# A change to a kernel

A Trainium2 kernel in raw Bass. Each change is traced through the code before it is run; then its result is given, and at the end why.

## The reference

~~~python
import numpy as np
import jax
import jax.numpy as jnp
def _softmax(x, axis=-1):
    return jax.nn.softmax(x, axis=axis)
def _gelu(x):
    return jax.nn.gelu(x, approximate=True)
def _silu(x):
    return jax.nn.silu(x)
def _sigmoid(x):
    return jax.nn.sigmoid(x)
def _layernorm(x, axis=-1, eps=1e-05):
    m = jnp.mean(x, axis=axis, keepdims=True)
    v = jnp.var(x, axis=axis, keepdims=True)
    return (x - m) / jnp.sqrt(v + eps)
def _scatter_add(tgt, idx, src, axis=0):
    return tgt.at[idx].add(src)
def _segment_sum(src, seg, n):
    return jax.ops.segment_sum(src, seg, n)
kernel_name = 'mk_gnn_resnorm_d2_gnn_r64_06a3cc'
def setup_inputs(seed: int=0):
    np.random.seed(seed)
    _w = jnp.asarray
    def _rec_inputs():
        import jax
        import jax.numpy as jnp
        _gk = jax.random.key(seed)
        x = -0.0008691 + 1 * jax.random.normal(jax.random.fold_in(_gk, 1), (100000, 128), jnp.float32)
        src = jax.random.randint(jax.random.fold_in(_gk, 2), (25000,), 0, 100000, jnp.int32)
        dst = jnp.minimum((100000 * jax.random.uniform(jax.random.fold_in(_gk, 3), (25000,)) ** 2.0).astype(jnp.int32), 99999)
        _o = jnp.argsort(dst, stable=True)
        src = src[_o]
        dst = dst[_o]
        return (x, src, dst)
    x, src, dst = _rec_inputs()
    def _L0_gnn_setup():
        import jax, jax.numpy as jnp
        import numpy as np
        N_ATOMS = 10000
        N_EDGES = 10000
        IN_F = 128
        OUT_F = 128
        key = jax.random.key(seed)
        k1, k2, k3, k4, k5, k6 = jax.random.split(key, 6)
        atom_features = jax.random.normal(k1, (N_ATOMS, IN_F), dtype=jnp.float32)
        edge_indices = jax.random.randint(k2, (2, N_EDGES), 0, N_ATOMS, dtype=jnp.int64)
        bm_lim = 1.0 / np.sqrt(IN_F * 2)
        bu_lim = 1.0 / np.sqrt(IN_F + OUT_F)
        W_msg = jax.random.uniform(k3, (IN_F * 2, OUT_F), jnp.float32, -bm_lim, bm_lim)
        b_msg = jax.random.uniform(k4, (OUT_F,), jnp.float32, -bm_lim, bm_lim)
        W_upd = jax.random.uniform(k5, (IN_F + OUT_F, OUT_F), jnp.float32, -bu_lim, bu_lim)
        b_upd = jax.random.uniform(k6, (OUT_F,), jnp.float32, -bu_lim, bu_lim)
        return {'atom_features': atom_features, 'edge_indices': edge_indices, 'W_msg': W_msg, 'b_msg': b_msg, 'W_upd': W_upd, 'b_upd': b_upd}
    _L0_gnn_all = _L0_gnn_setup()
    _L0_gnn_in = {k: v for k, v in _L0_gnn_all.items() if k in ('W_msg', 'b_msg', 'W_upd', 'b_upd')}
    del _L0_gnn_all
    def _L1_gnn_setup():
        import jax, jax.numpy as jnp
        import numpy as np
        N = 50000
        E = 25000
        IN = 128
        OUT = 128
        H = 4
        HD = OUT // H
        key = jax.random.key(seed)
        k1, k2, k3, k4, k5 = jax.random.split(key, 5)
        x = jax.random.normal(k1, (N, IN), dtype=jnp.float32)
        edge_index = jax.random.randint(k2, (2, E), 0, N, dtype=jnp.int64)
        W = jax.random.normal(k3, (OUT, IN), dtype=jnp.float32) * (1.0 / np.sqrt(IN))
        att_src = jax.random.normal(k4, (1, H, HD), dtype=jnp.float32) * 0.1
        att_dst = jax.random.normal(k5, (1, H, HD), dtype=jnp.float32) * 0.1
        return {'x': x, 'edge_index': edge_index, 'W': W, 'att_src': att_src, 'att_dst': att_dst}
    _L1_gnn_all = _L1_gnn_setup()
    _L1_gnn_in = {k: v for k, v in _L1_gnn_all.items() if k in ('W', 'att_src', 'att_dst')}
    del _L1_gnn_all
    return {'x': x, 'src': src, 'dst': dst, 'L0_gnn_W_msg': _L0_gnn_in['W_msg'], 'L0_gnn_b_msg': _L0_gnn_in['b_msg'], 'L0_gnn_W_upd': _L0_gnn_in['W_upd'], 'L0_gnn_b_upd': _L0_gnn_in['b_upd'], 'L1_gnn_W': _L1_gnn_in['W'], 'L1_gnn_att_src': _L1_gnn_in['att_src'], 'L1_gnn_att_dst': _L1_gnn_in['att_dst']}
def reference(x, src, dst, L0_gnn_W_msg, L0_gnn_b_msg, L0_gnn_W_upd, L0_gnn_b_upd, L1_gnn_W, L1_gnn_att_src, L1_gnn_att_dst):
    import jax
    import jax.numpy as jnp
    def _L0_gnn_ref(atom_features, edge_indices, W_msg, b_msg, W_upd, b_upd):
        import jax, jax.numpy as jnp
        import numpy as np
        N_ATOMS = 10000
        N_EDGES = 10000
        IN_F = 128
        OUT_F = 128
        src, dst = (edge_indices[0], edge_indices[1])
        edge_in = jnp.concatenate([atom_features[src], atom_features[dst]], axis=-1)
        messages = edge_in @ W_msg + b_msg
        agg = jax.ops.segment_sum(messages, dst, num_segments=atom_features.shape[0])
        upd_in = jnp.concatenate([atom_features, agg], axis=-1)
        return upd_in @ W_upd + b_upd
    def _L1_gnn_ref(x, edge_index, W, att_src, att_dst):
        import jax, jax.numpy as jnp
        import numpy as np
        N = 50000
        E = 25000
        IN = 128
        OUT = 128
        H = 4
        HD = OUT // H
        n = x.shape[0]
        loops = jnp.arange(n, dtype=edge_index.dtype)
        ei = jnp.concatenate([edge_index, jnp.stack([loops, loops])], axis=1)
        src, dst = (ei[0], ei[1])
        h = (x @ W.T).reshape(n, H, HD)
        a_src = jnp.sum(h * att_src, axis=-1)
        a_dst = jnp.sum(h * att_dst, axis=-1)
        alpha = a_src[src] + a_dst[dst]
        alpha = jax.nn.leaky_relu(alpha, negative_slope=0.2)
        m = jax.ops.segment_max(alpha, dst, num_segments=n)
        e = jnp.exp(alpha - m[dst])
        s = jax.ops.segment_sum(e, dst, num_segments=n)
        e = e / s[dst]
        msg = h[src] * (e[:, :, None] + 1.0)
        out = jax.ops.segment_sum(msg, dst, num_segments=n)
        return out.reshape(n, -1)
    edge_index = jnp.stack([src, dst])
    x = _layernorm(x + _L0_gnn_ref(x, edge_index, L0_gnn_W_msg, L0_gnn_b_msg, L0_gnn_W_upd, L0_gnn_b_upd), axis=-1)
    x = _layernorm(x + _L1_gnn_ref(x, edge_index, L1_gnn_W, L1_gnn_att_src, L1_gnn_att_dst), axis=-1)
    return x
_drawn_inputs = setup_inputs
def setup_inputs(seed=0):
    import zlib
    import numpy as np
    out = dict(_drawn_inputs(seed))
    spreads = {}
    factors = {'L0_gnn_b_msg': 8.0, 'L1_gnn_att_dst': 4.43}
    for name, (base, spread) in spreads.items():
        noise = np.random.default_rng([zlib.crc32(name.encode()), seed]).standard_normal(out[name].shape)
        drawn = base * np.exp(spread * noise) if base else spread * noise
        out[name] = jnp.asarray(drawn.astype(out[name].dtype))
    for name, factor in factors.items():
        out[name] = (out[name] * factor).astype(out[name].dtype)
    return out
~~~

## The kernel

This version passes the check below. Parts that the changes do not touch are left out, as marked.

~~~python
from contextlib import ExitStack
import numpy as np
import concourse.bass as bass
from concourse import mybir
F32, BF16, I32 = mybir.dt.float32, mybir.dt.bfloat16, mybir.dt.int32
ALU = mybir.AluOpType
ACT = mybir.ActivationFunctionType
AX = mybir.AxisListType
P = 128
EPS = 1e-5
ROOT_EPS = EPS ** 0.5
SLOPE = 0.2
BIG = 1e30
# ... lines 14 to 21 left out
def build(nc, x, src, dst, w_msg, b_msg, w_upd, b_upd, w_att, att_src, att_dst, out, delta_table, src_rows, node_rows):
    N, D = x.shape
    E = src.shape[0]
    H, HD = att_src.shape[1], att_src.shape[2]
    T = -(-E // P)
    ST = 4
    NV = T // ST
# ... lines 29 to 35 stand in the diff
    LOOPS = NV // BODY
    A_PER, B_PER, C_PER = 1, 2, 1
# ... lines 38 to 40 left out
    assert D == P and T == NV * ST and NV == LOOPS * BODY + 1 and N == FULL * GROUP + TAIL * J
    assert NG - C1 == 4 and T * P - E < T
    EDGES_LAST = E - (P - 1) * T
    HA = D + H
# ... lines 45 to 55 left out
    with ExitStack() as ctx:
        def sb(name, shape, dt=F32):
            return ctx.enter_context(nc.sbuf_tensor(name, shape, dt))
        def sem(name):
            return ctx.enter_context(nc.semaphore(name))
        def sems(name, n):
# ... lines 62 to 67 stand in the diff
        dst_write = sb("dst_write", [P, T], I32)
        next_first = sb("next_first", [P, 1], I32)
        same = sb("same", [P, T])
        is_last = sb("is_last", [P, T])
        not_last = sb("not_last", [P, T])
        in_first = sb("in_first", [P, T])
        in_tail = sb("in_tail", [P, T])
        deg = sb("deg", [P, T])
        ones_t = sb("ones_t", [P, T])
        ends = sb("ends", [P, 2])
# ... lines 78 to 83 stand in the diff
        carry_from = sb("carry_from", [P, P])
        back_from = sb("back_from", [P, P])
        ident = sb("ident", [P, P])
        ones_f = sb("ones_f", [P, P])
        ones_b = sb("ones_b", [P, P], BF16)
        w_yz = sb("w_yz", [P, 2 * D])
        w_m1 = sb("w_m1", [P, D])
# ... lines 91 to 97 stand in the diff
        q_z = sb("q_z", [P, 2, 2])
        root_z = sb("root_z", [P, 2, 2])
# ... lines 100 to 105 left out
        e_t = sb("e_t", [P, 2, ST * D])
# ... lines 107 to 111 left out
        r_e = sb("r_e", [P, ST])
# ... lines 113 to 120 left out
        self_term, edge_term = delta, ring[:, 0:2, :]
# ... lines 122 to 146 left out
        carry_made, carry_ready, carry_done = sem("carry_made"), sem("carry_ready"), sem("carry_done")
        dst_landed = sems("dst_landed", 4)
        sums_made, e1_made, et_ready, e2_made = sem("sums_made"), sem("e1_made"), sem("et_ready"), sem("e2_made")
# ... lines 150 to 157 left out
        alpha_made, soft_dve, soft_pe, soft_act = sem("alpha_made"), sem("soft_dve"), sem("soft_pe"), sem("soft_act")
        own_weighted, weighted, summed = sem("own_weighted"), sem("weighted"), sem("summed")
        tail_made, tail_carry = sem("tail_made"), sem("tail_carry")
# ... lines 161 to 167 left out
        XT_BANK, YZ_BANK = 0, 2
# ... lines 169 to 190 left out
        def is_end(v):
            return isinstance(v, int) and v == NV - 1
# ... lines 193 to 195 left out
        def parts_of(g):
            return TAIL if isinstance(g[0], int) and g[0] == NG - 1 else P
        def dense_order(gs):
            return [(g, None if isinstance(g[0], int) and g[0] == 0 else before(g)) for g in gs]
# ... lines 200 to 207 stand in the diff
        @block.sync
        def _(sp):
# ... lines 210 to 214 left out
            sp.dma_start(b_rows, b_upd.rearrange("(a d) -> a d", a=1).to_broadcast([P, D])).then_inc(w_loaded, 16)
            sp.dma_start(bm_row, b_msg.rearrange("(a d) -> a d", a=1).to_broadcast([P, D])).then_inc(w_loaded, 16)
# ... lines 217 to 220 left out
            for a, b in ((0, 112), (112, P - 1)):
                sp.dma_start(src_i[a:b, :], src[a * T:b * T].rearrange("(p t) -> p t", t=T)).then_inc(src_loaded, 16)
                sp.dma_start(dst_i[a:b, :], dst[a * T:b * T].rearrange("(p t) -> p t", t=T)).then_inc(dst_loaded, 16)
            tail_edges = slice((P - 1) * T, E)
# ... lines 225 to 261 left out
            def step_a(v, i, s, gs, first):
                dense(gs)
                sp.wait_ge(ysrc_made, v + 1)
                sp.dma_start(src_rows[:, bass.ds(v * ST * D, ST * D)], y_src[:, s % 2, :]).then_inc(src_saved[s % 2], 16)
# ... lines 266 to 269 left out
            def zero_piece(piece):
                sp.dma_start(delta_zero[:, bass.ds(piece * ZW, ZW)], zeros).then_inc(zero_filled, 16)
# ... lines 272 to 277 left out
            def store_node(v, i, s):
                sp.wait_ge(x1_made, v + 1)
                sp.dma_start(node_rows[:, bass.ds(v * ST * D, ST * D)], node[:, s % 2, :]).then_inc(node_stored[s % 2], 16)
# ... lines 281 to 286 left out
            def load_ys(v, s):
                atleast(sp, y2_made, v - 1)
                sp.dma_start(ring[:, 2 + s % 2, :], src_rows[:, bass.ds(v * ST * D, ST * D)]).then_inc(xs_loaded[s % 2], 16)
# ... lines 290 to 302 left out
            def load_node(v, s):
                atleast(sp, total_made, v - 3)
                sp.dma_start(x_in[:, s % 4, :], node_rows[:, bass.ds(v * ST * D, ST * D)]).then_inc(node_loaded[s % 4], 16)
# ... lines 306 to 312 left out
        def _(pool):
# ... lines 314 to 325 left out
            pool.affine_select(out=head_mask, in_=head_mask, compare_op=ALU.is_ge, fill=0.0, base=0,
                               pattern=[[-HD, H]], channel_multiplier=1).then_inc(pool_const, 1)
            pool.wait_ge(pool_const, 6)
            pool.affine_select(out=head_mask, in_=head_mask, compare_op=ALU.is_ge, fill=0.0, base=HD - 1,
                               pattern=[[HD, H]], channel_multiplier=-1).then_inc(pool_const, 1)
# ... lines 331 to 374 left out
            for v in range(NV):
                k = v % 2
                if v >= 2:
                    pool.wait_ge(y2_made, v - 1)
                for j in range(ST):
# ... lines 380 to 386 stand in the diff
            for v in range(NV):
                k = v % 4
                pool.wait_ge(fin_made, v + 1)
                for j in range(ST):
                    pool.indirect_dma_start(out[:, :],
                                            bass.IndirectOffsetOnAxis(ap=dst_write[:, v * ST + j:v * ST + j + 1], axis=0),
# ... lines 393 to 397 left out
        def _(pe):
# ... lines 399 to 418 left out
            def transpose_x(g):
# ... lines 420 to 423 left out
                for j in range(J):
                    mm = pe.transpose(bank[:, XT_BANK, j * P:j * P + parts], x_in[0:parts, k, j * D:(j + 1) * D],
                                      ident[0:parts, 0:parts])
                mm.then_inc(xt_made, 1)
            def make_yz(g):
# ... lines 429 to 431 left out
                for half in range(2):
                    atleast(pe, out_ready, 2 * n + half - 1)
                    b = YZ_BANK + half
                    pe.matmul(bank[0:parts, b, :], ones_b[:, 0:parts], bias_yz[:, :], start=True, stop=True)
                    for j in range(2):
                        r = (2 * half + j) * P
                        mm = pe.matmul(bank[0:parts, b, j * 256:j * 256 + 256], x_t[:, k % 2, r:r + parts], w_yz[:, :],
                                       start=False, stop=True, skip_group_check=True)
                    mm.then_inc(yz_made, 1)
            def transpose4(b, buf):
# ... lines 442 to 455 stand in the diff
                transpose4(1, ring[:, s % 4, :]).then_inc(a1_made, 1)
            def a2(v, s):
                pe.wait_ge(at_ready, v + 1)
# ... lines 459 to 469 stand in the diff
                    transpose_x(g)
                a2(v, s)
# ... lines 472 to 478 left out
            def e1(v, i, s):
                pe.wait_ge(dst_landed[s % 4], 16 * ST * (i + 1 if s < 4 else i + 2))
                if isinstance(v, int) and v == 0:
                    pe.wait_ge(at_ready, NV)
                atleast(pe, et_ready, v)
                transpose4(1, ring[:, s % 4, :]).then_inc(e1_made, 1)
# ... lines 485 to 493 stand in the diff
                transpose4(4, node[:, k, :]).then_inc(e3_made, 1)
# ... lines 495 to 500 stand in the diff
                mm.then_inc(e4_made, 1)
            def step_b(v, i, s, gs, first):
# ... lines 503 to 506 left out
                if not first:
# ... lines 508 to 510 left out
                    transpose_x(g)
                    make_yz(done)
                if not is_end(v):
# ... lines 514 to 525 stand in the diff
            def soft_matmul(count, lhsT, rhs, region):
                pe.wait_ge(soft_dve, count)
                pe.matmul(region, lhsT, rhs, start=True, stop=True).then_inc(soft_pe, 1)
# ... lines 529 to 534 left out
            def c4(v, k):
                pe.wait_ge(yt_ready, v + 1)
                atleast(pe, h2_made, v - 1)
                if isinstance(v, int) and v == 0:
                    pe.wait_ge(soft_dve, SOFT_BACK1 + 1)
                for j in range(ST):
                    mm = pe.matmul(bank[:, 6 - 2 * k + j // 2, (j % 2) * HA:(j % 2 + 1) * HA], e_t[:, k, j * P:(j + 1) * P],
                                   w_ha[:, 0:HA], start=True, stop=True)
                mm.then_inc(c4_made, 1)
            def step_c(v, i, s, gs, first):
# ... lines 545 to 547 left out
                if not first:
# ... lines 549 to 554 left out
                if not first:
# ... lines 556 to 560 left out
            pe.wait_ge(h2_made, NV)
            soft_matmul(SOFT_MAX, ones_f[:, :], rest, bank[:, 1, :])
# ... lines 563 to 570 stand in the diff
                transpose4(s % 2, x_in[:, s % 4, :]).then_inc(d_t_made, 1)
            def d_h(v, s):
                pe.wait_ge(d_t_ready, v + 1)
                atleast(pe, parts_made, v - 1)
                for j in range(ST):
                    c = slice(j * P, (j + 1) * P)
                    mm = pe.matmul(bank[:, 2 + s % 2, c], e_t[:, s % 2, c], w_h[:, :], start=True, stop=True)
                mm.then_inc(d_h_made, 1)
# ... lines 579 to 581 left out
            def total_terms(v, s):
# ... lines 583 to 585 left out
                pe.matmul(bank[:, b, :], ident[:, :], edge_term[:, s % 2, :], start=False, stop=True).then_inc(total_made, 1)
            def step_d(v, i, s, gs, first):
                if not is_end(v):
                    d_transpose(v + 1, i, s + 1)
                total_x1(v, s)
# ... lines 591 to 600 stand in the diff
            def mean_square(out1, in_, squares_to):
                return nc.scalar.activation(squares_to, in_, ACT.Square, scale=float(D) ** -0.5, accum_out=out1)
            def dense_stats(g):
                n, u, k = g
                parts = parts_of(g)
                for half in range(2):
                    act.wait_ge(yz_made, 2 * n + half + 1)
                    for j in range(2):
                        last = mean_square(q_z[0:parts, half, j:j + 1], bank[0:parts, YZ_BANK + half, j * 256:j * 256 + 256],
                                           squares[0:parts, half, j, :])
                    last.then_inc(stats_done, 1)
                    act.wait_ge(stats_done, 2 * n + half + 1)
                    atleast(act, s_made, 2 * n + half - 1)
                    nc.scalar.activation(root_z[0:parts, half, :], q_z[0:parts, half, :], ACT.Sqrt,
                                         bias=eps_col[0:parts, 1:2]).then_inc(root_done, 1)
            def keep_a1(v, k):
                act.wait_ge(a1_made, v + 1)
                atleast(act, a2_made, v - 1)
                nc.scalar.copy(e_t[:, k, :], bank[:, 1, :]).then_inc(at_ready, 1)
            def keep_ysrc(v, i, s):
# ... lines 621 to 623 left out
                nc.scalar.copy(y_src[:, s % 2, :], bank[:, b, :]).then_inc(ysrc_made, 1)
# ... lines 625 to 633 left out
            def keep_e1(v, k):
# ... lines 635 to 638 left out
                nc.scalar.copy(e_t[:, k, :], bank[:, 1, :]).then_inc(et_ready, 1)
            def keep_e3(v):
                act.wait_ge(e3_made, v + 1)
                atleast(act, e4_made, v)
                nc.scalar.copy(x1_t[:, :], bank[:, 4, :]).then_inc(x1t_ready, 1)
            def edge_squares(v, k, made, used, done):
                act.wait_ge(made, v + 1)
                atleast(act, used, v)
                for j in range(ST):
                    last = mean_square(ms_e[:, j:j + 1], y_e[:, k, j * D:(j + 1) * D], squares_e[:, j, :])
                last.then_inc(ms_made, 1)
                act.wait_ge(ms_made, v + 1 if done is sq_done else v + 1 + NV)
                nc.scalar.activation(root_e[:, :], ms_e[:, :], ACT.Sqrt, bias=eps_col[:, 1:2]).then_inc(done, 1)
# ... lines 652 to 665 left out
            def keep_c3(v, k):
                act.wait_ge(c3_made, v + 1)
                atleast(act, c4_made, v - 1)
                nc.scalar.copy(e_t[:, k, :], bank[:, 1, :]).then_inc(yt_ready, 1)
            def step_c(v, i, s, gs, first):
                order = dense_order(gs)
                if not first:
# ... lines 673 to 677 left out
            dense_stats(LAST_GROUP)
            keep_c3(NV - 1, (NV - 1) % 2)
# ... lines 680 to 685 stand in the diff
                nc.scalar.copy(e_t[:, s % 2, :], bank[:, s % 2, :]).then_inc(d_t_ready, 1)
            def root(v, s):
                act.wait_ge(mv_made, v + 1)
                atleast(act, rstd_made, v - 1)
                nc.scalar.activation(root_o[:, s % 2, :], mv[:, s % 2, :, 1], ACT.Sqrt, bias=eps_col[:, 0:1]
                                     ).then_inc(root_o_done, 1)
            def finish(v, i, s):
                act.wait_ge(norm_ready, v + 1)
                atleast(act, out_scattered[s % 4], 16 * ST * i)
                for j in range(ST):
                    c = slice(j * D, (j + 1) * D)
                    last = nc.scalar.activation(out_st[:, s % 4, c], bank[:, 4 + s % 4, c], ACT.Identity,
                                                bias=shift[:, s % 2, j:j + 1], scale=rstd[:, s % 2, j:j + 1])
                last.then_inc(fin_made, 1)
# ... lines 700 to 709 stand in the diff
            finish(NV - 2, (NV - 2) // 4, NV - 2)
            root(NV - 1, NV - 1)
            finish(NV - 1, (NV - 1) // 4, NV - 1)
        @block.vector
        def _(dve):
            v_ = nc.vector
            chain = {"setup": 0, "masks": 0, "soft": 0}
            def mask_step(ins):
                chain["masks"] += 1
                ins.then_inc(masks_chain, 1)
                dve.wait_ge(masks_chain, chain["masks"])
            def centre(out_, in_, k):
                mask_step(v_.tensor_reduce(means[:, k:k + 1], in_, AX.X, ALU.add))
                mask_step(v_.tensor_scalar(means[:, k:k + 1], means[:, k:k + 1], 1.0 / D, None, ALU.mult))
                return v_.tensor_scalar(out_, in_, means[:, k:k + 1], None, ALU.subtract)
            def make_masks():
                dve.wait_ge(dst_loaded, 64)
                v_.memset(same[:, 0:1], 0.0)
# ... lines 728 to 741 left out
                v_.tensor_tensor_scan(deg[:, :], same[:, :], ones_t[:, :], 0.0, ALU.mult, ALU.add).then_inc(masks_made, 1)
                dve.wait_ge(masks_made, 1)
            def make_weights():
# ... lines 745 to 766 left out
                mask_step(v_.tensor_tensor(tr[3], tr[3], junk[:, :], ALU.add))
# ... lines 768 to 770 left out
                v_.tensor_scalar(w_m1[:, :], bank[:, 2, 0:P], ROOT_EPS, None, ALU.mult)
                v_.tensor_scalar(w_yc[:, D:2 * D], bank[:, 2, P:2 * P], ROOT_EPS, None, ALU.mult)
                for w in (w_yz, w_yc):
# ... lines 774 to 778 left out
                mask_step(v_.tensor_scalar(part[:, 2 * D:3 * D], bank[:, 2, 2 * P:3 * P], ROOT_EPS, None, ALU.mult))
                mask_step(v_.tensor_copy(piece, bias_f))
                mask_step(v_.tensor_scalar(acc_b, piece, ident[:, 0:1], None, ALU.mult))
                mask_step(v_.tensor_tensor(bias_rest, bias_f, piece, ALU.subtract))
                mask_step(v_.tensor_copy(piece, bias_rest))
# ... lines 784 to 791 stand in the diff
                last.then_inc(weights_ready, 1)
            def keep_xt(g):
# ... lines 794 to 800 left out
            def finish_dense(g):
# ... lines 802 to 804 left out
                for half in range(2):
                    m = 2 * n + half + 1
                    dve.wait_ge(root_done, m)
                    v_.reciprocal(s_z[0:parts, half, :], root_z[0:parts, half, :]).then_inc(s_made, 1)
# ... lines 809 to 813 left out
            def scan_tile(v, s, j):
                t = v * ST + j
                got = bank[:, 5 + 2 * (s % 2), j * D:(j + 1) * D]
                if isinstance(t, int) and t == 0:
                    v_.tensor_copy(rows[:, 0, :], got).then_inc(scanned, 1)
                    return
                dve.wait_ge(scanned, t)
                v_.scalar_tensor_tensor(rows[:, bass.ds(t, 1), :].rearrange("p a d -> p (a d)"),
                                        rows[:, bass.ds(t - 1, 1), :].rearrange("p a d -> p (a d)"),
                                        same[:, bass.ds(t, 1)], got, ALU.mult, ALU.add).then_inc(scanned, 1)
            def step_a(v, i, s, gs, first):
# ... lines 825 to 831 left out
                    if done is not None:
                        finish_dense(done)
# ... lines 834 to 841 stand in the diff
            def col(buf, t):
# ... lines 843 to 848 stand in the diff
                for j in range(ST):
                    t = v * ST + j
                    last = v_.scalar_tensor_tensor(delta[:, k, j * D:(j + 1) * D], carry_row[:, :], col(in_first, t), row(t),
                                                   ALU.mult, ALU.add)
                last.then_inc(sums_made, 1)
            def make_delta(v, s):
                k = s % 2
                dve.wait_ge(sums_made, v + 1)
                dve.wait_ge(e2_made, v + 1)
                for j in range(ST):
                    c = slice(j * D, (j + 1) * D)
                    last = v_.scalar_tensor_tensor(delta[:, k, c], bank[:, 6 + j // 2, (j % 2) * 2 * D + D:(j % 2 + 1) * 2 * D],
                                                   col(deg, v * ST + j), delta[:, k, c], ALU.mult, ALU.add)
                last.then_inc(delta_made, 1)
# ... lines 863 to 869 left out
            def make_x1(v, k, stored):
                dve.wait_ge(sq_done, v + 1)
                v_.reciprocal(r_e[:, :], root_e[:, :]).then_inc(r_made, 1)
# ... lines 873 to 875 left out
                for j in range(ST):
                    c = slice(j * D, (j + 1) * D)
                    last = v_.tensor_scalar(node[:, k, c], y_e[:, k, c], r_e[:, j:j + 1], None, ALU.mult)
                last.then_inc(x1_made, 1)
# ... lines 880 to 916 left out
            def back_scan(buf, first_value):
                for h in range(H):
                    last = v_.tensor_tensor_scan(buf[:, h, ::-1], not_last[:, ::-1], buf[:, h, ::-1], 0.0, ALU.mult, ALU.add)
                return last
            def add_carry(buf, mask, op=ALU.add):
                for h in range(H):
                    last = v_.scalar_tensor_tensor(buf[:, h, :], mask[:, :], carry4[:, h:h + 1], buf[:, h, :], ALU.mult, op)
# ... lines 924 to 935 left out
            v_.tensor_scalar(pen_last, is_last[:, :], BIG, -BIG, ALU.mult, ALU.add)
            v_.tensor_scalar(pen_same, same[:, :], BIG, -BIG, ALU.mult, ALU.add)
            soft(v_.tensor_scalar(pen_first, in_first[:, :], BIG, -BIG, ALU.mult, ALU.add))
            soft(v_.tensor_tensor(heads(hE), heads(hC), pen_last.rearrange("p (u t) -> p u t", u=1).to_broadcast([P, H, T]),
                                  ALU.add))
            def make_y2(v, i, s):
# ... lines 942 to 945 left out
                v_.tensor_tensor(y_e[:, s % 2, :], ring[:, s % 2, :], ring[:, 2 + s % 2, :], ALU.add).then_inc(y2_made, 1)
            def make_r2(v):
                dve.wait_ge(sq2_done, v + 1)
                atleast(dve, h2_made, v)
                v_.reciprocal(r_e[:, :], root_e[:, :]).then_inc(r2_made, 1)
            def keep_h2(v, k):
                dve.wait_ge(r2_made, v + 1)
# ... lines 953 to 959 stand in the diff
                                            r_e[:, 2 * b:2 * b + 2].rearrange("p (u j) -> p u j", u=1
                                                                              ).to_broadcast([P, H, 2]), ALU.mult)
                last.then_inc(h2_made, 1)
            def alpha_add(v):
                now = bass.ds(v * ST, ST)
                dve.wait_ge(h2_made, v + 1)
                v_.tensor_tensor(hD[:, :, now], edge_a[:, :, now], hA[:, :, now], ALU.add).then_inc(alpha_made, 1)
            def alpha_leaky(v):
                now = bass.ds(v * ST, ST)
# ... lines 969 to 971 left out
            def alpha_max(v):
                now = bass.ds(v * ST, ST)
                dve.wait_ge(alpha_made, 3 * v + 2)
                v_.tensor_tensor(hE[:, :, now], hE[:, :, now], hD[:, :, now], ALU.max).then_inc(alpha_made, 1)
            def step_c(v, i, s, gs, first):
# ... lines 977 to 1005 left out
            for h in range(H):
                last = v_.tensor_tensor_scan(hB[:, h, :], pen_same, hE[:, h, :], -BIG, ALU.add, ALU.max)
            soft(last)
            for h in range(H):
                last = v_.tensor_scalar(rest[:, h * P:(h + 1) * P], ident[:, :], hB[:, h, T - 1:T], None, ALU.mult)
            soft(last, wait=False)
            assert chain["soft"] == SOFT_MAX
            v_.tensor_scalar(junk[:, :], back_from[:, :], BIG, -BIG, ALU.mult, ALU.add).then_inc(masks_chain, 1)
# ... lines 1014 to 1019 left out
            for h in range(H):
                last = v_.scalar_tensor_tensor(hE[:, h, :], pen_first, carry4[:, h:h + 1], hB[:, h, :], ALU.add, ALU.max)
# ... lines 1022 to 1033 left out
            dve.wait_ge(soft_act, 1)
            for h in range(H):
                last = v_.tensor_tensor_scan(hA[:, h, :], same[:, :], hB[:, h, :], 0.0, ALU.mult, ALU.add)
            soft(last, wait=False)
# ... lines 1038 to 1041 left out
            soft(add_carry(hA, in_first))
            dve.wait_ge(soft_act, 2)
            soft(v_.scalar_tensor_tensor(heads(hD), heads(hA), TINY, heads(hC), ALU.max, ALU.add))
# ... lines 1045 to 1050 left out
            soft(v_.tensor_copy(carry4[:, :], bank[:, 6, 0:H]))
            soft(add_carry(hA, in_tail))
# ... lines 1053 to 1068 stand in the diff
            def edge_sum(v, s):
                k = s % 2
# ... lines 1071 to 1077 stand in the diff
                dve.wait_ge(d_h_made, v + 1)
                hd = bank[:, 2 + k, :].rearrange("p (j h c) -> p j h c", h=H, c=HD)
                w = hC[:, :, bass.ds(v * ST, ST)].rearrange("p h (j u) -> p j h u", u=1).to_broadcast([P, ST, H, HD])
                v_.tensor_tensor(self_term[:, k, :].rearrange("p (j h c) -> p j h c", h=H, c=HD), hd, w, ALU.mult
                                 ).then_inc(parts_made, 1)
            def norms(v, s):
                k = s % 2
                dve.wait_ge(total_made, v + 1)
                atleast(dve, norm_ready, v - 1)
                for j in range(ST):
                    last = v_.bn_stats(bn6[:, k, j, :], bank[:, 4 + s % 4, j * D:(j + 1) * D])
                last.then_inc(stats_made, 1)
                dve.wait_ge(stats_made, v + 1)
                v_.tensor_tensor(mv[:, k, :, 0], bn6[:, k, :, 1], bn6[:, k, :, 4], ALU.add)
                v_.tensor_tensor(cv_sum[:, :], bn6[:, k, :, 2], bn6[:, k, :, 5], ALU.add)
                v_.tensor_tensor(m_diff[:, :], bn6[:, k, :, 1], bn6[:, k, :, 4], ALU.subtract).then_inc(diff_made, 1)
                dve.wait_ge(diff_made, v + 1)
                v_.scalar_tensor_tensor(m_sq[:, :], m_diff[:, :], 0.25, m_diff[:, :], ALU.mult, ALU.mult).then_inc(m_sq_made, 1)
                dve.wait_ge(m_sq_made, v + 1)
                v_.scalar_tensor_tensor(mv[:, k, :, 1], cv_sum[:, :], 1.0 / D, m_sq[:, :], ALU.mult, ALU.add
                                        ).then_inc(mv_made, 1)
            def scales(v, s):
                k = s % 2
                dve.wait_ge(root_o_done, v + 1)
                atleast(dve, fin_made, v - 1)
                v_.reciprocal(rstd[:, k, :], root_o[:, k, :]).then_inc(rstd_made, 1)
                dve.wait_ge(rstd_made, v + 1)
                v_.scalar_tensor_tensor(shift[:, k, :], mv[:, k, :, 0], -0.5, rstd[:, k, :], ALU.mult, ALU.mult
# ... lines 1106 to 1116 stand in the diff
            scales(NV - 1, NV - 1)
_INS = ["x", "src", "dst", "L0_gnn_W_msg", "L0_gnn_b_msg", "L0_gnn_W_upd", "L0_gnn_b_upd", "L1_gnn_W", "L1_gnn_att_src",
# ... lines 1119 to 1137 left out
~~~

## The check

Each version is built for the chip and then run in the instruction-level simulator with its race detector on. The run must end, and the outputs must be finite and agree with the reference within bounds. A version can fail by a data race, a semaphore race, a deadlock, NaN or inf, wrong values, a read of memory that it has not written, or a refusal by the build. The simulator fills memory that was never written with NaN and refuses most reads of bytes that still belong to an earlier tile. The race detector takes semaphore waits and drains, with what follows from them, as order. Queue order serves between TensorE's matmuls and transposes, except in the row-tile case below; on another engine it does not order a compute instruction's write after an earlier compute instruction's read, whatever the distance. It also counts as data races, when nothing orders them, two engines on one PSUM bank and 32-partition quadrant, reads included; two matmuls from different row tiles of one tiling mode into one bank and quadrant; and two Pool instructions in which different Q7 cores both read or both write the same 16 partitions, the cores being counted from each operand's start partition. A wait on an engine's compute instruction covers its earlier compute instructions. Most reads of SBUF or PSUM bytes last written under another tensor's name are refused, padding included.

## Change 1, to the kernel above

~~~diff
--- before.py
+++ after.py
@@ -29,7 +29,8 @@
     J = 4
     GROUP = P * J
     FULL = N // GROUP
-    SUMF = HD // 2
+    SUMF = HD // 4
+    OWN = 4 * SUMF
     TAIL = (N - FULL * GROUP) // J
     NG = FULL + 1
     BODY = 4
@@ -62,6 +63,7 @@
             return [sem(f"{name}{k}") for k in range(n)]
         bank = ctx.enter_context(nc.psum_tensor("bank", [P, 8, 512], F32))
         rows = sb("rows", [P, T, D])
+        features = rows[:, :, :].rearrange("p t d -> p (t d)").rearrange("p (d t) -> p d t", t=T)
         src_i = sb("src_i", [P, T], I32)
         dst_i = sb("dst_i", [P, T], I32)
         dst_read = sb("dst_read", [P, T], I32)
@@ -78,6 +80,7 @@
         heads_all = sb("heads_all", [P, 8 * H, T])
         node_a = heads_all[:, 0:2 * H, :]
         edge_a, hA, hB, hC, hD, hE = [heads_all[:, k * H:(k + 1) * H, :] for k in range(2, 8)]
+        same_rep = heads_all[:, H:H + SUMF, :]
         carry4 = sb("carry4", [P, H])
         carry_row = sb("carry_row", [P, D])
         carry_deg = sb("carry_deg", [P, 1])
@@ -91,7 +94,7 @@
         w_yc = sb("w_yc", [P, 2 * D])
         w_ha = sb("w_ha", [P, D + 2 * H])
         w_h, w_a = w_ha[:, 0:D], w_ha[:, D:D + 2 * H]
-        bias_yz, bias_ym, bias_yc = [sb(name, [P, 4 * D], BF16) for name in ("bias_yz", "bias_ym", "bias_yc")]
+        bias_yz, bias_y, bias_c = [sb(name, [P, 4 * D], BF16) for name in ("bias_yz", "bias_y", "bias_c")]
         x_in = sb("x_in", [P, 4, J * D])
         x_t = sb("x_t", [P, 2, J * D])
         out_st = sb("out_st", [P, 4, J * D])
@@ -200,8 +203,8 @@
         def fills(v, i, s):
             return v // 2 + 1 if isinstance(v, int) else i * (BODY // 2) + s // 2 + 1
         def weight_features(eng, f):
-            r = rows[:, :, f:f + SUMF]
-            w = hE[:, f // HD, :].rearrange("p (t u) -> p t u", u=1).to_broadcast([P, T, SUMF])
+            r = features[:, f:f + SUMF, :]
+            w = hE[:, f // HD, :].rearrange("p (u t) -> p u t", u=1).to_broadcast([P, SUMF, T])
             return eng.tensor_tensor(r, r, w, ALU.mult)
         LAST_GROUP = (NG - 1, NG // 4 - 1, 3)
         block = ctx.enter_context(nc.Block())
@@ -380,7 +383,7 @@
                     gather(delta_table[:, :], src_i, v * ST + j, tile_of(ring, k, j), ds_landed[k])
             pool.wait_ge(soft_dve, SOFT_W)
             pool.wait_ge(h2_made, NV)
-            for f in range(SUMF, D, SUMF):
+            for f in range(OWN, D, SUMF):
                 weight_features(pool, f).then_inc(weighted, 1)
             for k in range(4):
                 pool.wait_ge(out_stored[k], 16 * (NG // 4))
@@ -442,14 +445,6 @@
                 for j in range(ST):
                     mm = pe.transpose(bank[:, b, j * P:(j + 1) * P], buf[:, j * D:(j + 1) * D], ident[:, :])
                 return mm
-            def product_pairs(b, buf, w, bias):
-                for half in range(2):
-                    pe.matmul(bank[:, b + half, :], ones_b[:, :], bias[:, :], start=True, stop=True)
-                    for j in range(2):
-                        r = (2 * half + j) * P
-                        mm = pe.matmul(bank[:, b + half, j * 2 * D:(j + 1) * 2 * D], buf[:, r:r + P], w[:, :],
-                                       start=False, stop=True, skip_group_check=True)
-                return mm
             def a1(v, i, s):
                 pe.wait_ge(src_landed[s % 4], 16 * ST * (i + 1 if s < 4 else i + 2))
                 atleast(pe, at_ready, v)
@@ -459,11 +454,13 @@
                 atleast(pe, ysrc_made, v - 1)
                 atleast(pe, scanned, v * ST - ST)
                 b = 4 + 2 * (s % 2)
-                pe.matmul(bank[:, b, :], ones_b[:, :], bias_ym[:, :], start=True, stop=True)
+                pe.matmul(bank[:, b, :], ones_b[:, :], bias_y[:, :], start=True, stop=True)
+                pe.matmul(bank[:, b + 1, :], ones_b[:, :], bias_c[:, :], start=True, stop=True)
                 for j in range(ST):
                     c = slice(j * P, (j + 1) * P)
                     pe.matmul(bank[:, b, c], e_t[:, s % 2, c], w_yz[:, 0:D], start=False, stop=True, skip_group_check=True)
-                    mm = pe.matmul(bank[:, b + 1, c], e_t[:, s % 2, c], w_m1[:, :], start=True, stop=True)
+                    mm = pe.matmul(bank[:, b + 1, c], e_t[:, s % 2, c], w_m1[:, :], start=False, stop=True,
+                                   skip_group_check=True)
                 mm.then_inc(a2_made, 1)
             def step_a(v, i, s, gs, first):
                 for g, done in dense_order(gs):
@@ -485,9 +482,15 @@
             def e2(v, s):
                 pe.wait_ge(et_ready, v + 1)
                 atleast(pe, y_made, v)
-                if isinstance(v, int) and v == 0:
-                    pe.wait_ge(carry_done, 1)
-                product_pairs(6, e_t[:, s % 2, :], w_yc, bias_yc).then_inc(e2_made, 1)
+                for half in range(2):
+                    for j in range(2):
+                        t = (2 * half + j) * P
+                        pe.matmul(bank[:, 6 + half, j * 2 * D:(j + 1) * 2 * D], e_t[:, s % 2, t:t + P], w_yc[:, :],
+                                  start=True, stop=True)
+                    mm = pe.matmul(bank[:, 6 + half, :].rearrange("p (j c) -> p j c", j=2)[:, :, 0:D], ones_b[:, :],
+                                   bias_y[:, 0:2 * D].rearrange("p (j c) -> p j c", j=2),
+                                   start=False, stop=True, skip_group_check=True)
+                mm.then_inc(e2_made, 1)
             def e3(v, k):
                 pe.wait_ge(x1_made, v + 1)
                 atleast(pe, x1t_ready, v)
@@ -495,6 +498,8 @@
             def e4(v):
                 pe.wait_ge(x1t_ready, v + 1)
                 atleast(pe, a_kept, v)
+                if isinstance(v, int) and v == 0:
+                    pe.wait_ge(carry_done, 1)
                 for j in range(ST):
                     mm = pe.matmul(bank[:, 5, 2 * H * j:2 * H * (j + 1)], x1_t[:, j * P:(j + 1) * P], w_a[:, :],
                                    start=True, stop=True)
@@ -514,12 +519,12 @@
                     e1(v + 1, i, s + 1)
                 if not first:
                     e4(v - 1)
+            e1(0, 0, 0)
             pe.wait_ge(scanned, T)
             pe.wait_ge(ysrc_made, NV)
             pe.wait_ge(carry_ready, 1)
-            pe.matmul(bank[:, 7, 0:D], carry_from[:, :], rows[:, T - 1, :], start=True, stop=True)
-            pe.matmul(bank[:, 7, D:D + 1], carry_from[:, :], deg[:, T - 1:T], start=True, stop=True).then_inc(carry_made, 1)
-            e1(0, 0, 0)
+            pe.matmul(bank[:, 5, 0:D], carry_from[:, :], rows[:, T - 1, :], start=True, stop=True)
+            pe.matmul(bank[:, 5, D:D + 1], carry_from[:, :], deg[:, T - 1:T], start=True, stop=True).then_inc(carry_made, 1)
             over_steps(pe, B0, B_PER, step_b)
             e3(NV - 1, (NV - 1) % 2)
             e4(NV - 1)
@@ -563,8 +568,10 @@
             soft_matmul(SOFT_BACK2, back_from[:, :], hA[:, :, 0], bank[:, 4, 0:H])
             soft_matmul(SOFT_SUM, carry_from[:, :], hA[:, :, T - 1], bank[:, 5, 0:H])
             soft_matmul(SOFT_BACK3, back_from[:, :], hA[:, :, 0], bank[:, 6, 0:H])
-            pe.wait_ge(summed, H * HD // SUMF)
-            pe.matmul(bank[:, 7, 0:D], carry_from[:, :], rows[:, T - 1, :], start=True, stop=True).then_inc(tail_made, 1)
+            def tail_sums():
+                pe.wait_ge(summed, H * HD // SUMF)
+                pe.matmul(bank[:, 7, 0:D], carry_from[:, :], features[:, :, T - 1], start=True, stop=True).then_inc(tail_made, 1)
+                pe.wait_ge(tail_carry, 1)
             def d_transpose(v, i, s):
                 pe.wait_ge(node_loaded[s % 4], 16 * (i + 1 if s < 4 else i + 2))
                 atleast(pe, d_t_ready, v - 1)
@@ -591,10 +598,10 @@
                 if not is_end(v):
                     d_h(v + 1, s + 1)
                 total_terms(v, s)
-            pe.wait_ge(tail_carry, 1)
             pe.wait_ge(soft_dve, SOFT_W)
             d_transpose(0, 0, 0)
             d_h(0, 0)
+            tail_sums()
             over_steps(pe, A0, 0, step_d)
         @block.scalar
         def _(act):
@@ -680,6 +687,8 @@
             act.wait_ge(soft_dve, SOFT_EXP)
             nc.scalar.activation(hB[:, :, :], hB[:, :, :], ACT.Exp).then_inc(soft_act, 1)
             nc.scalar.activation(hC[:, :, :], hC[:, :, :], ACT.Exp).then_inc(soft_act, 1)
+            nc.scalar.copy(same_rep, same[:, :].rearrange("p (u t) -> p u t", u=1).to_broadcast([P, SUMF, T])
+                           ).then_inc(soft_act, 1)
             def d_keep_t(v, s):
                 act.wait_ge(d_t_made, v + 1)
                 atleast(act, d_h_made, v - 1)
@@ -700,10 +709,15 @@
             def step_d(v, i, s, gs, first):
                 if not is_end(v):
                     d_keep_t(v + 1, s + 1)
-                if not isinstance(v, int) or v >= 2:
+                if isinstance(v, int) and v < 3:
+                    if v > 0:
+                        finish(v - 1, 0, v - 1)
+                    if v < 2:
+                        root(v, v)
+                    return
+                if not isinstance(v, int) or v > 3:
                     finish(v - 2, i if s >= 2 else i - 1, s + 2)
-                if not first:
-                    root(v - 1, s + 1)
+                root(v - 1, s + 1)
             act.wait_ge(c4_made, NV)
             d_keep_t(0, 0)
             over_steps(act, A0, 0, step_d)
@@ -784,8 +798,8 @@
                 mask_step(v_.scalar_tensor_tensor(acc_b, piece, ident[:, 1:2], acc_b, ALU.mult, ALU.add))
                 mask_step(v_.tensor_tensor(bias_f, bias_rest, piece, ALU.subtract))
                 mask_step(v_.scalar_tensor_tensor(acc_b, bias_f, ident[:, 2:3], acc_b, ALU.mult, ALU.add))
-                for bias, k in ((bias_yz, 1), (bias_ym, 0), (bias_yc, 2)):
-                    for c, m in ((0, 0), (1, k)):
+                for bias, blocks in ((bias_yz, (0, 1)), (bias_y, (0, 0)), (bias_c, (2, 2))):
+                    for c, m in enumerate(blocks):
                         last = v_.tensor_copy(bias[:, :].rearrange("p (a c) -> p a c", a=2)[:, :, c * D:(c + 1) * D],
                                               acc_b[:, m * D:(m + 1) * D].rearrange("p (u d) -> p u d", u=1
                                                                                     ).to_broadcast([P, 2, D]))
@@ -834,8 +848,8 @@
             make_weights()
             over_steps(dve, A0, A_PER, step_a)
             dve.wait_ge(carry_made, 1)
-            v_.tensor_copy(carry_deg[:, :], bank[:, 7, D:D + 1])
-            mask_step(v_.tensor_copy(carry_row[:, :], bank[:, 7, 0:D]))
+            v_.tensor_copy(carry_deg[:, :], bank[:, 5, D:D + 1])
+            mask_step(v_.tensor_copy(carry_row[:, :], bank[:, 5, 0:D]))
             v_.scalar_tensor_tensor(deg[:, :], in_first[:, :], carry_deg[:, :], deg[:, :], ALU.mult, ALU.add
                                     ).then_inc(carry_done, 1)
             dve.wait_ge(carry_done, 1)
@@ -843,6 +857,8 @@
                 return buf[:, bass.ds(t, 1)]
             def row(t):
                 return rows[:, bass.ds(t, 1), :].rearrange("p a d -> p (a d)")
+            def feature_row(t):
+                return features[:, :, bass.ds(t, 1)].rearrange("p d a -> p (d a)")
             def make_sums(v, i, s):
                 k = s % 2
                 atleast(dve, delta_written[k], 16 * ST * (fills(v, i, s) - 1))
@@ -953,7 +969,7 @@
                 dve.wait_ge(c4_made, v + 1)
                 for j in range(ST):
                     b, c0 = 6 - 2 * k + j // 2, (j % 2) * HA
-                    v_.tensor_scalar(row(v * ST + j), bank[:, b, c0:c0 + D], r_e[:, j:j + 1], None, ALU.mult)
+                    v_.tensor_scalar(feature_row(v * ST + j), bank[:, b, c0:c0 + D], r_e[:, j:j + 1], None, ALU.mult)
                 for b in range(2):
                     last = v_.tensor_tensor(edge_a[:, :, bass.ds(v * ST + 2 * b, 2)],
                                             bank[:, 6 - 2 * k + b, 0:2 * HA].rearrange("p (j c) -> p c j", j=2)[:, D:HA, :],
@@ -1053,16 +1069,18 @@
             soft(v_.tensor_tensor(heads(hE), heads(hB), heads(hA), ALU.mult))
             soft(v_.tensor_scalar(heads(hE), heads(hE), 1.0, None, ALU.add))
             assert chain["soft"] == SOFT_W
-            weight_features(v_, 0).then_inc(own_weighted, 1)
+            for f in range(0, OWN, SUMF):
+                weight_features(v_, f).then_inc(own_weighted, 1)
             soft(v_.tensor_tensor(heads(hC), heads(hC), heads(hA), ALU.mult))
             soft(v_.tensor_scalar(heads(hC), heads(hC), 1.0, None, ALU.add))
-            dve.wait_ge(own_weighted, 1)
+            dve.wait_ge(own_weighted, OWN // SUMF)
+            dve.wait_ge(soft_act, 3)
             for f in range(0, D, SUMF):
-                if f > 0:
-                    dve.wait_ge(weighted, f // SUMF)
-                for d in range(f, f + SUMF):
-                    last = v_.tensor_tensor_scan(rows[:, :, d], same[:, :], rows[:, :, d], 0.0, ALU.mult, ALU.add)
-                last.then_inc(summed, 1)
+                if f >= OWN:
+                    dve.wait_ge(weighted, (f - OWN) // SUMF + 1)
+                r = features[:, f:f + SUMF, :].rearrange("p d t -> p (d t)")
+                v_.tensor_tensor_scan(r, same_rep.rearrange("p d t -> p (d t)"), r, 0.0, ALU.mult, ALU.add
+                                      ).then_inc(summed, 1)
             dve.wait_ge(tail_made, 1)
             v_.tensor_copy(carry_row[:, :], bank[:, 7, 0:D]).then_inc(tail_carry, 1)
             dve.wait_ge(tail_carry, 1)
@@ -1071,7 +1089,7 @@
                 atleast(dve, total_made, v - 1)
                 for j in range(ST):
                     t = v * ST + j
-                    v_.scalar_tensor_tensor(edge_term[:, k, j * D:(j + 1) * D], carry_row[:, :], col(in_first, t), row(t),
+                    v_.scalar_tensor_tensor(edge_term[:, k, j * D:(j + 1) * D], carry_row[:, :], col(in_first, t), feature_row(t),
                                             ALU.mult, ALU.add)
             def self_part(v, s):
                 k = s % 2
@@ -1106,11 +1124,17 @@
                                         ).then_inc(norm_ready, 1)
             def step_d(v, i, s, gs, first):
                 edge_sum(v, s)
-                if not isinstance(v, int) or v >= 2:
+                if isinstance(v, int) and v < 3:
+                    if v > 0:
+                        scales(v - 1, v - 1)
+                    self_part(v, s)
+                    if v < 2:
+                        norms(v, v)
+                    return
+                if not isinstance(v, int) or v > 3:
                     scales(v - 2, s + 2)
                 self_part(v, s)
-                if not first:
-                    norms(v - 1, s + 3)
+                norms(v - 1, s + 3)
             over_steps(dve, A0, 0, step_d)
             scales(NV - 2, NV - 2)
             norms(NV - 1, NV - 1)
~~~

### Trace

1. Hunks in order.
- Constants: `SUMF = HD // 4` (8), `OWN` = 32. `features`: the bytes of `rows` as [P, 128, 196]. `same_rep`: heads 4..11 of `heads_all`.
- `bias_ym, bias_yc` become `bias_y, bias_c`.
- `weight_features` works on `features`; Pool starts at `OWN`.
- `product_pairs` is removed. `a2` puts a bias in bank b+1. `e2` is rewritten over banks 6, 7; its `carry_done` wait goes to `e4`.
- `e1(0)` moves before the carry matmuls, which go to bank 5.
- `tail_sums` moves after `d_h(0, 0)`.
- ScalarE fills `same_rep`, `soft_act` third increment. `step_d` on ScalarE and VectorE runs its first trips earlier.
- Bias building, carry copies from bank 5, `feature_row`, feature-wise scans.

2. Sizes: E = 25000, T = 196, NV = 49, LOOPS = 12. Pool runs f = 32, 40, ..., 120: 12 increments of `weighted`. The VectorE waits are `(f - OWN) // SUMF + 1`: 1 at f = 32, 12 at f = 120. `own_weighted` gets 4, and 4 is awaited. `summed` gets 16, and `H * HD // SUMF` is 16. The counts agree.

3. Does the joined scan leak from one feature into the next? Eight features lie end to end, 196 elements each. At each start the multiplier is `same[:, 0]`, which `v_.memset(same[:, 0:1], 0.0)` makes zero, so state is 0*prev + r. It resets properly.

4. Does `same_rep` trample live data? Heads 4..7 are the upper half of `node_a`, 8..11 are `edge_a`; `hA` begins at 12. `alpha_add` reads `edge_a` in phase C. The copy follows `act.wait_ge(soft_dve, SOFT_EXP)`, after the VectorE work counted there, and printed lines past SOFT_EXP use only hA to hE, `same`, and the masks. Where the `pen_` buffers lie is left out, but their printed uses precede the exponentials. VectorE waits `soft_act` 3 before reading.

5. Is the layout switch of `rows` ordered? `keep_h2` writes `feature_row(t)`, strided columns that overlap many old rows. The last old readers are in `make_sums` on VectorE, and `make_delta` waits `sums_made` v+1 there, up to 49, before phase C. The PE read for the carry is covered by `dve.wait_ge(carry_made, 1)`. Weighting follows `h2_made` NV on Pool, and `alpha_add` waits it on VectorE. `edge_sum` reads after `tail_made`, which needs `summed` 16. Consistent.

6. Carry in bank 5: scans read banks 5 and 7, and PE waits `scanned` T. The next writer of bank 5 is `e4(0)`, now behind `carry_done`. `e2(0)` writes banks 6 and 7, whose readers are covered by `ysrc_made` NV and `scanned` T. `e1(0)` uses bank 1 after `at_ready` NV. VectorE's carry path waits only `carry_made`, so no cycle appears there in the printed lines.

7. Bias algebra. The loop gives `bias_y` block 0 four times and `bias_c` block 2 four times. Each message now carries the block 2 bias, so its scan yields deg times that bias; `make_delta` multiplies `col(deg, ...)` by the c half without bias. `deg` is scanned and carried with the same mask, so the sum is unchanged. In `a2`, bank b+1 gets the bias with start=True over all 512 columns, then four products with start=False. The bits are set everywhere, so these add.

8. `e2` uses the opposite order. For half = 0, bank 6:
`pe.matmul(bank[:, 6 + half, j * 2 * D:(j + 1) * 2 * D], ..., start=True, stop=True)`.
At j = 0 it clears the written-bits of bank 6, writes columns 0..255 and sets their bits. At j = 1 it is start=True again, in the same 2 KiB bank. The Trainium skill's PSUM page states that such a first matmul clears the bits of the whole bank on the quadrants written, not only its own columns. So bits 0..255 become clear with data kept, and 256..511 are written and set.

9. Then the bias matmul, start=False, onto `[:, :, 0:D]` of the two halves: columns 0..127 and 256..383. Does it add on both? Columns 256..383 have set bits and add. Columns 0..127 have clear bits, so the matmul overwrites: the product x·w_y of tile j = 0 is lost and the bias alone stays. Columns 128..255, the c half, keep their data. Could any write between restore the bits? None stands between them in `e2`. `skip_group_check=True` also drops the group check's objection, if there is one. Bank 7 behaves alike, so tiles 0 and 2 of every four are hit, for all v from 0 to 48.

10. What uses columns 0..127? They are the y half of `w_yc`, that is the node row's own term before normalisation; the lines that read it (863 to 869) are left out, but the printed part of `make_delta` takes only the D..2D part from these banks, and the removed code put the y bias on exactly this half. `e2` waits `y_made` before rewriting, so y is read from here. Half of the dst rows then start from a constant bias instead of their features. After `make_x1` and phase D such rows are finite and far from the reference, and are scattered to the output.

11. `tail_sums`: bank 7 is not written by `d_transpose(0)` (bank 0) or `d_h(0)` (bank 2), and PE waits `tail_carry` before `step_d`. `d_h(0)` needs `d_t_ready` 1, which ScalarE gives after `c4_made` NV; no cycle.

12. `step_d` first trips. VectorE: v=0 norms(0); v=1 scales(0), norms(1); v=2 scales(1); v=3 norms(2, 6), bank 6; v=4 scales(2), norms(3). ScalarE: v=0 root(0); v=1 finish(0), root(1); v=2 finish(1); v=3 root(2); v=4 finish(2, 0, 2). Each index occurs once. norms(1) rewrites `cv_sum` after scales(0), whose `root_o_done` follows `mv_made` 1, so that reuse is ordered. PE at v=0 needs `d_t_ready` 2, given before root(0). At v=48 the tail lines continue unchanged.

13. Weighing: races, counts and space show no break in the printed lines. The certain fault is in `e2`: the second start=True in one bank clears the bits under the first product, and the later bias replaces it. PSUM data stay finite and the queue order makes it the same on every schedule. The forecast is wrong values.

Verdict before the run: it gives wrong values (chance of passing: 4 in 100).

### Result

The version gave wrong values.

~~~text
output 0 (100000, 128): relative error 2.871e-01 (under 2e-2 is asked for); farthest at (61287, 87): 2.4233431816101074 for -2.17879319190979
~~~

## Trying a fix

Steps 8 and 9 found it: the j = 1 `start=True` in `e2` clears the bits under the j = 0 product. The message's relative error 2.871e-01 against 2e-2, farthest at (61287, 87), fits bias replacing the node's own term; which tile that row used is not printed.

~~~diff
--- before.py
+++ after.py
@@ -487,5 +487,5 @@
                         t = (2 * half + j) * P
                         pe.matmul(bank[:, 6 + half, j * 2 * D:(j + 1) * 2 * D], e_t[:, s % 2, t:t + P], w_yc[:, :],
-                                  start=True, stop=True)
+                                  start=(j == 0), stop=True, skip_group_check=True)
                     mm = pe.matmul(bank[:, 6 + half, :].rearrange("p (j c) -> p j c", j=2)[:, :, 0:D], ones_b[:, :],
                                    bias_y[:, 0:2 * D].rearrange("p (j c) -> p j c", j=2),
~~~

The j = 0 product clears the whole bank's bits once and sets columns 0..255. The j = 1 product finds clear bits on 256..511, overwrites and sets them. The bias then adds on both y parts. Semaphores, space and order stay as they were, and the race detector reported nothing. The remaining risk is a second numeric fault hidden under the first, such as in the moved message bias or the feature layout; the trace found both consistent. Chance of passing: 93 in 100.

The patched version passed the check.

The run confirms the cause: with one `start=True` per bank in `e2`, the outputs agree with the reference, and the change's other hunks passed along with it, though none was tested alone. It was not run on a chip. The patch cures the fault, adds no wait and gives up no part of the change. Issuing the bias first in each bank, as `a2` does, would be another place to mend. That the y half is the node's own term rests on left-out lines.

## Why change 1 failed

The deciding rule is the Trainium skill's page on PSUM: a first matmul clears the written-bits of its whole 2 KiB bank on the quadrants it writes and leaves the data, and a later matmul without that flag overwrites wherever the bit is clear.

The earlier kernel was safe because `product_pairs` put one bias over the full bank with `start=True` and added both products with `start=False`.

A chip would be harmed too: the page gives this as measured on trn2, with no error raised.

The trace in hindsight. The forecast was right, and by the real cause. Steps 8 and 9 decided it.

Step 6 is false in "VectorE's carry path waits only `carry_made`". The printed path also waits on `masks_chain`, through `mask_step`, and on `carry_done`. VectorE increments both itself, so the absence of a cycle stands. Step 4 is too narrow in "use only hA to hE, `same`, and the masks": the printed lines after the exponentials also use `carry4`, PSUM and `rows`. Of `heads_all` they use only hA to hE besides `same_rep` itself, so its conclusion is not touched.

Recounting gives T = 196, NV = 49, 12 `weighted` increments, 4 `own_weighted` and 16 `summed`, as step 2 has them.

Step 10 inferred the reader of the y half from left-out lines, and step 4 rested partly on the unseen place of the `pen_` buffers.

The patched version keeps the `features` layout, `same_rep`, the moved bias and the carry in bank 5, and it passed the check, in line with steps 3 to 7.

To carry over. When a bias matmul is moved behind products that share a PSUM bank, list every `start=True` in that bank between a product and the matmul meant to add to it: each one clears the bits of the whole bank on the quadrants it writes, and the add becomes an overwrite.
